# A change to a kernel

A Trainium2 kernel in raw Bass. Each change is traced through the code before it is run; then its result is given, and at the end why.

## The inputs

The reference program's inputs, by name, type and shape:

~~~text
x: float32 [64, 128, 384]
adj: int32 [64, 128, 128]
L0_gnn_W1: float32 [384, 384]
L0_gnn_b1: float32 [384]
L0_gnn_W2: float32 [384, 384]
L0_gnn_b2: float32 [384]
L0_gnn_W3: float32 [384, 384]
L0_gnn_b3: float32 [384]
L0_gnn_W4: float32 [384, 384]
L0_gnn_b4: float32 [384]
L0_ffn_weight_t: int8 [384, 384]
L0_ffn_bias: float32 [384]
~~~

## The kernel

This version passes the check below. Parts that the changes do not touch are left out, as marked.

~~~python
from contextlib import ExitStack
import concourse.bass as bass
from concourse import mybir
ALU = mybir.AluOpType
ACT = mybir.ActivationFunctionType
AX = mybir.AxisListType
F32 = mybir.dt.float32
F16 = mybir.dt.float16
BF16 = mybir.dt.bfloat16
I32 = mybir.dt.int32
U32 = mybir.dt.uint32
EPS = 1e-5
SCALE = 28.0
NEG = -1e9
KEEP = 3e38
ACT_SCALE = 0.02
EFF_SCALE = ACT_SCALE * 0.01
MAGIC = 1.5 * 2.0**23
XS = 16.0
PS = 4096.0
DIA, NOSELF, PRIOR = range(3)
BY_Y, BY_A, BY_V = range(3)
TINY = 1e-20
class Step:
    def __init__(self, eng, value, peeled):
        self.value = value
        self.peeled = peeled
        self.plus = {k: max(0, value + k) if peeled else value + k for k in (-2, -1, 0, 1, 2)}
        if not peeled:
            for k in self.plus:
                eng.compute_val(self.plus[k])
    def __add__(self, k):
        return self.plus[k]
    def __sub__(self, k):
        return self.plus[-k]
def build(nc, x, adj, W1, b1, W2, b2, W3, b3, W4, b4, Wq, bias, out):
    B, P, D = x.shape
    G = 4
    NG = B // G
    C = D // P
    Y2 = D + 1
    assert P == 128 and D % P == 0 and B % (2 * G) == 0 and D < 512
    with ExitStack() as ctx:
        def sb(name, shape, dt=F32):
            return ctx.enter_context(nc.sbuf_tensor(name, shape, dt))
        def sem(name):
            return ctx.enter_context(nc.semaphore(name))
        def sems(name, n):
            return [sem(f"{name}{i}") for i in range(n)]
        ps = ctx.enter_context(nc.psum_tensor("ps", [P, 8, 512], F32))
# ... lines 51 to 57 left out
        s_bank = ps[:, 3, :]
        w_in = sb("w_in", [P, 4, C, D + 1])
        wq_in = sb("wq_in", [P, C, D // 4], I32)
        wq = sb("wq", [P, C, D], BF16)
# ... lines 62 to 65 left out
        w4t = sb("w4t", [P, C, D])
        a32 = sb("a32", [P, C, D + 1])
        c32 = sb("c32", [P, D + 1])
        c_col = sb("c_col", [P, C])
        c_diag = sb("c_diag", [P, C, P])
        b3w4 = sb("b3w4", [P, D])
        y32 = sb("y32", [P, C, 2 * D])
        a_hi = sb("a_hi", [P, C, D], F16)
        a_lo = sb("a_lo", [P, C, D], F16)
        yw_hi = sb("yw_hi", [P, C, 2 * D + 2], F16)
        yw_lo = sb("yw_lo", [P, C, 2 * D + 2], F16)
        ident = sb("ident", [P, P])
        ident16 = sb("ident16", [P, P], F16)
        identb = sb("identb", [P, P], BF16)
        wmax = sb("wmax", [P, 3 * C + 2])
        wmax_all = sb("wmax_all", [P, 3 * C + 2])
        top = sb("top", [P, 3])
        pow2 = sb("pow2", [P, 3])
        rpow2 = sb("rpow2", [P, 3])
        w_scale = sb("w_scale", [P, 3])
        r_k = sb("r_k", [P, 1])
        beta_s = sb("beta_s", [P, 1])
# ... lines 88 to 123 left out
        ex = sb("ex", [P, 3, G, P])
        esum = sb("esum", [P, 3, G])
        rsum = sb("rsum", [P, 3, G])
        rr = sb("rr", [P, G])
        u = sb("u", [P, G, P])
        fexp = sb("fexp", [P, G, P])
        f2 = sb("f2", [P, G, P])
        fsum = sb("fsum", [P, G])
        rf = sb("rf", [P, G])
        fn = sb("fn", [P, G, P])
        pn = sb("pn", [P, G, P])
        f_hl = sb("f_hl", [P, 2, G, P], F16)
        ft_hl = sb("ft_hl", [P, 2, G, P], F16)
        pt_hi = sb("pt_hi", [P, G * P], F16)
        pt_lo = sb("pt_lo", [P, G * P], F16)
        gt_hi = sb("gt_hi", [P, G * P], F16)
        gt_lo = sb("gt_lo", [P, G * P], F16)
        x1 = sb("x1", [P, 2, G, D])
        st2 = sb("st2", [P, G, 6])
        mv2 = sb("mv2", [P, G, 2])
        ve2 = sb("ve2", [P, G])
        rs2 = sb("rs2", [P, G])
        mr2 = sb("mr2", [P, G])
        nm2 = sb("nm2", [P, G])
        xq = sb("xq", [P, G, D], BF16)
        xqt = sb("xqt", [P, G, C, P], BF16)
        flat_w = w_in[:].rearrange("p n c d -> p (n c d)")
        o_t = flat_w[:, 0:2 * G * D].rearrange("p (s g d) -> p s g d", s=2, g=G)
        v2 = flat_w[:, 2 * G * D:3 * G * D].rearrange("p (g d) -> p g d", g=G)
        w_loaded = sems("w_loaded", 4)
        b9_loaded = sem("b9_loaded")
        b_loaded = sem("b_loaded")
        wq_loaded = sem("wq_loaded")
        ident_zero = sem("ident_zero")
        ident_ready = sem("ident_ready")
        ident_cast = sem("ident_cast")
        wq_ready = sem("wq_ready")
        bwide_ready = sem("bwide_ready")
        prep_pe = sem("prep_pe")
        prep_sb = sem("prep_sb")
        prep_chain = sem("prep_chain")
        y_max_ready = sem("y_max_ready")
        y_max_shared = sem("y_max_shared")
        y_scale_ready = sem("y_scale_ready")
        yw_hi_ready = sem("yw_hi_ready")
        yw_ready = sem("yw_ready")
        a_max_ready = sem("a_max_ready")
        a_max_shared = sem("a_max_shared")
        v_ready = sem("v_ready")
        scales_ready = sem("scales_ready")
        a_hi_ready = sem("a_hi_ready")
        a_ready = sem("a_ready")
        b34_ready = sem("b34_ready")
        x_loaded = sems("x_loaded", 2)
        adj_loaded = sems("adj_loaded", 2)
        stored = sems("stored", 2)
        st1_done, mv1_done, ve1_done, rs1_done, mr1_done, nm1_done = (
            sem(n) for n in ("st1_done", "mv1_done", "ve1_done", "rs1_done", "mr1_done", "nm1_done"))
        xn_done = sem("xn_done")
        xb_done = sem("xb_done")
        xt_ps = sems("xt_ps", C)
        xt_hi_done = sems("xt_hi_done", C)
        xt_lo_done = sems("xt_lo_done", C)
        y_ps = sems("y_ps", 2 * G)
        y_hi_done = sems("y_hi_done", 2 * G)
        y_lo_done = sems("y_lo_done", 2 * G)
        q_ps = sems("q_ps", C)
        q_hi_done = sems("q_hi_done", C)
        q_lo_done = sems("q_lo_done", C)
        s_ps = sem("s_ps")
        keep_done = sem("keep_done")
# ... lines 195 to 200 left out
        pbias_done = sem("pbias_done")
        ex_done = sems("ex_done", 3)
        rsum_done = sem("rsum_done")
        rsum2_done = sem("rsum2_done")
# ... lines 205 to 220 left out
        gt_lo_done = sem("gt_lo_done")
        o_ps = sems("o_ps", G)
        x1_done = sems("x1_done", G)
        st2_done = sem("st2_done")
        mv2_done = sem("mv2_done")
# ... lines 226 to 229 left out
        xq_done = sem("xq_done")
        xqt_ps = sems("xqt_ps", 2)
        xqt_done = sems("xqt_done", 2)
        z_ps = sems("z_ps", G)
        x1b_done = sem("x1b_done")
        out_done = sems("out_done", G)
        x_dram = x.rearrange("(k g) n d -> k n g d", g=G)
        adj_dram = adj.rearrange("(k g) n m -> k n g m", g=G)
        out_dram = out.rearrange("(k g) n d -> k n g d", g=G)
        def steps(eng, step):
            for t in range(4):
                step(Step(eng, t, True), t % 2, t >= 1, t >= 2)
            with eng.Fori(0, (NG - 6) // 2) as i:
                for half in (0, 1):
                    step(Step(eng, 2 * i + (4 + half), False), half, True, True)
            step(Step(eng, NG - 2, True), NG % 2, True, True)
        def last(eng):
            return [Step(eng, NG + k, True) for k in (-1, 0, 1)]
        def slot_count(t, half, ahead):
            odd = (half + ahead) % 2
            if t.peeled:
                return 16 * ((t.value + ahead - odd) // 2 + 1)
            return (t.value + (ahead - odd + 2)) * 8
        block = ctx.enter_context(nc.Block())
        @block.sync
        def _(sp):
            def load(t, half, ahead):
                g, slot = t.value + ahead, (half + ahead) % 2
                sp.dma_start(x_t[:, slot], x_dram[g] if isinstance(g, int) else
                             x_dram[bass.ds(g, 1)].rearrange("k n g d -> (k n) g d")
                             ).then_inc(x_loaded[slot], 16)
                sp.dma_start(adj_t[:, slot], adj_dram[g] if isinstance(g, int) else
                             adj_dram[bass.ds(g, 1)].rearrange("k n g m -> (k n) g m")
                             ).then_inc(adj_loaded[slot], 16)
            first = Step(sp, 0, True)
            for n, w in ((3, W4), (2, W3), (1, W2), (0, W1)):
                sp.dma_start(w_in[:, n, :, 0:D], w.rearrange("(c p) d -> p c d", p=P)
                             ).then_inc(w_loaded[n], 16)
            load(first, 0, 0)
            load(first, 0, 1)
            sp.dma_start(wq_in[:], Wq.rearrange("(c p) m -> p c m", p=P)).then_inc(wq_loaded, 16)
            def step(t, half, b, c):
                if not (t.peeled and t.value + 2 >= NG):
                    sp.wait_ge(xb_done, t + 1)
                    sp.wait_ge(keep_done, t + 1)
                    sp.wait_ge(masked_done, t + 1)
                    load(t, half, 2)
                if c:
                    g = t.value - 2
                    for i in range(G):
                        sp.wait_ge(out_done[i], t - 1)
                    dst = out_dram[g] if isinstance(g, int) else \
                        out_dram[bass.ds(g, 1)].rearrange("k n g d -> (k n) g d")
                    sp.dma_start(dst, o_t[:, half]).then_inc(stored[half], 16)
            def finish():
                for g in (NG - 3, NG - 2):
                    for i in range(G):
                        sp.wait_ge(out_done[i], g + 1)
                    sp.dma_start(out_dram[g], o_t[:, g % 2]).then_inc(stored[g % 2], 16)
                for i in range(G):
                    sp.wait_ge(out_done[i], NG)
                    sp.dma_start(out_dram[NG - 1, :, i], o_t[:, 1, i]).then_inc(stored[1], 16)
                sp.wait_ge(stored[0], 16 * (NG // 2))
                sp.wait_ge(stored[1], 16 * (NG // 2 + G - 1))
            steps(sp, step)
            finish()
        @block.tensor
        def _(pe):
            def prep():
                bank = [0]
                def take():
                    i = bank[0]
                    if i >= 8:
                        pe.wait_ge(prep_sb, i - 7)
                    bank[0] += 1
                    return ps[:, i % 8, :]
                def summed(acc, width, stationary, moving):
                    for k in range(C):
                        mm = pe.matmul(acc[:, 0:width], stationary(k), moving(k),
                                       start=(k == 0), stop=(k == C - 1))
                    mm.then_inc(prep_pe, 1)
                pe.wait_ge(ident_ready, 1)
                for n in (3, 2):
                    pe.wait_ge(w_loaded[n], 16)
                    for i in range(C):
                        acc = take()
                        for k in range(C):
                            mm = pe.transpose(acc[:, P * k:P * (k + 1)],
                                              w_in[:, n, k, P * i:P * (i + 1)], ident[:])
                        mm.then_inc(prep_pe, 1)
                pe.wait_ge(b9_loaded, 16 * 3)
                pe.transpose(take()[:, 0:3 * C], b9[:], ident[0:3 * C, 0:3 * C]).then_inc(prep_pe, 1)
                pe.wait_ge(prep_sb, C)
                for i in range(C):
                    summed(take(), D, lambda k: w_in[:, 2, k, P * i:P * (i + 1)], lambda k: w4t[:, k, :])
                pe.wait_ge(w_loaded[0], 16)
                pe.wait_ge(w_loaded[1], 16)
                pe.wait_ge(prep_sb, 2 * C + 1)
                for i in range(C):
                    summed(take(), D + 1, lambda k: w_in[:, 0, k, P * i:P * (i + 1)],
                           lambda k: w_in[:, 1, k, :])
                pe.wait_ge(bwide_ready, 2)
                summed(take(), D + 1, lambda k: bwide[:, 0, k, :], lambda k: w_in[:, 1, k, :])
                pe.wait_ge(prep_sb, 2 + 3 * C)
                transposes_x(Step(pe, -1, True), False)
                summed(take(), D, lambda k: bwide[:, 1, k, :], lambda k: w4t[:, k, :])
                pe.wait_ge(prep_sb, 3 + 4 * C)
                pe.wait_ge(yw_ready, 1)
                pe.wait_ge(ident_cast, 1)
            def product(acc, pairs, opens=True, closes=True):
                for n, (st, mv) in enumerate(pairs):
                    mm = pe.matmul(acc, st, mv, start=(opens and n == 0), stop=(closes and n == len(pairs) - 1))
                return mm
            def transpose_x(chunk):
                for i in range(G):
                    mm = pe.transpose(xt_bank[chunk][:, P * i:P * (i + 1)],
                                      xn[:, i, P * chunk:P * (chunk + 1)], ident[:])
                mm.then_inc(xt_ps[chunk], 1)
            def y_unit(half, n):
                i, second = divmod(n, 2)
                lo, hi = (D, D + Y2) if second else (0, D)
                cols, rows = slice(lo, hi), slice(P * i, P * (i + 1))
                pairs = []
                for k in range(C):
                    pairs += [(xt_hi[:, half, k, rows], yw_hi[:, k, cols]),
                              (xt_hi[:, half, k, rows], yw_lo[:, k, cols]),
                              (xt_lo[:, half, k, rows], yw_hi[:, k, cols])]
                product(ring_w[n % 4][:, 0:hi - lo], pairs).then_inc(y_ps[n], 1)
            def q_unit(half, j):
                cols = slice(P * j, P * (j + 1))
                pairs = []
                for k in range(C):
                    pairs += [(a_hi[:, k, cols], xt_hi[:, half, k, :]), (a_hi[:, k, cols], xt_lo[:, half, k, :]),
                              (a_lo[:, k, cols], xt_hi[:, half, k, :])]
                product(q_bank[j], pairs).then_inc(q_ps[j], 1)
            def z_unit(i):
                product(ring_w[i][:, 0:D], [(xqt[:, i, k, :], wq[:, k, :]) for k in range(C)]
                        ).then_inc(z_ps[i], 1)
            def o_pairs(half, i):
                rows = slice(P * i, P * (i + 1))
                ys = 1 - half
                one, two = slice(0, D), slice(D, 2 * D)
                return ([(ft_hl[:, 0, i, :], y_hi[:, ys, i, one]), (ft_hl[:, 0, i, :], y_lo[:, ys, i, one]),
                         (ft_hl[:, 1, i, :], y_hi[:, ys, i, one])],
                        [(gt_hi[:, rows], y_hi[:, ys, i, two]), (gt_hi[:, rows], y_lo[:, ys, i, two]),
                         (gt_lo[:, rows], y_hi[:, ys, i, two])])
            def o_unit(half, i):
                f_pairs, pf_pairs = o_pairs(half, i)
                product(ring_w[i][:, 0:D], f_pairs + pf_pairs).then_inc(o_ps[i], 1)
            def transposes_x(t, b):
                pe.wait_ge(xn_done, t + 2)
                pe.wait_ge(ft_done, t + 0)
                transpose_x(0)
                pe.wait_ge(q_lo_done[1], t + 1)
                transpose_x(1)
                if b:
                    pe.wait_ge(gt_lo_done, t + 0)
                else:
                    pe.wait_ge(q_lo_done[0], t + 1)
                transpose_x(2)
            def quantised_t(h):
                for i in range(2):
                    for k in range(C):
                        mm = pe.transpose(u_bank[h][:, P * (C * i + k):P * (C * i + k + 1)],
                                          xq[:, 2 * h + i, P * k:P * (k + 1)], identb[:])
                mm.then_inc(xqt_ps[h], 1)
            def p_t(t, late=0):
                pe.wait_ge(pn_done, t + 0)
                for i in range(G):
                    mm = pe.transpose(pt_bank[late][:, P * i:P * (i + 1)], pn[:, i, :], ident[:])
                mm.then_inc(pt_ps, 1)
            def f_t(t, late=0):
                pe.wait_ge(f_lo_done, t + 0)
                for h in range(2):
                    for i in range(G):
                        mm = pe.transpose(ft_bank[late][:, P * (G * h + i):P * (G * h + i + 1)],
                                          f_hl[:, h, i, :], ident16[:])
                mm.then_inc(ft_ps, 1)
            def pf_t(t, late=0):
                pe.wait_ge(pt_lo_done, t + 0)
                for i in range(G):
                    rows = slice(P * i, P * (i + 1))
                    mm = product(gt_bank[late][:, rows], [
                        (f_hl[:, 0, i, :], pt_hi[:, rows]), (f_hl[:, 0, i, :], pt_lo[:, rows]),
                        (f_hl[:, 1, i, :], pt_hi[:, rows])])
                mm.then_inc(gt_ps, 1)
            def scores(t, half):
                pe.wait_ge(q_lo_done[2], t + 1)
                for i in range(G):
                    rows = slice(P * i, P * (i + 1))
                    pairs = []
                    for k in range(C):
                        pairs += [(q_hi[:, k, rows], xt_hi[:, half, k, rows]),
                                  (q_hi[:, k, rows], xt_lo[:, half, k, rows]),
                                  (q_lo[:, k, rows], xt_hi[:, half, k, rows])]
                    mm = product(s_bank[:, rows], pairs)
                mm.then_inc(s_ps, 1)
            def ys_and_q0(t, half, b, c):
                first = t.peeled and t.value == 0
# ... lines 429 to 451 left out
            def z_units(t, units):
                for n in units:
                    pe.wait_ge(xqt_done[n // 2], t - 1)
                    pe.wait_ge(y_lo_done[4 + n], t + 1)
                    z_unit(n)
            def o_units(t, half, c):
                pe.wait_ge(ft_done, t + 0)
                pe.wait_ge(gt_lo_done, t + 0)
                pe.wait_ge(y_lo_done[2 * G - 1], t + 0)
                for n in range(G):
                    if c:
                        pe.wait_ge(out_done[n], t - 1)
                    else:
                        pe.wait_ge(y_lo_done[4 + n], t + 1)
                    o_unit(half, n)
# ... lines 467 to 489 left out
            def finish():
                t, t1, t2 = last(pe)
                ys_and_q0(t, 1, True, True)
                pe.wait_ge(xqt_done[1], t - 1)
                q_unit(1, 1)
# ... lines 495 to 502 left out
                pf_t(t, 1)
                o_units(t, 1, False)
                for n in range(G):
                    if n == G // 2:
# ... lines 507 to 516 left out
                for n in range(G):
                    pe.wait_ge(out_done[n], t1 - 2)
                    product(ring_w[n][:, 0:D], o_pairs(0, n)[0], closes=False)
                pe.wait_ge(gt_lo_done, t1 + 0)
                for n in range(G):
                    product(ring_w[n][:, 0:D], o_pairs(0, n)[1], opens=False).then_inc(o_ps[n], 1)
                pe.wait_ge(xq_done, t1 - 1)
                quantised_t(0)
                quantised_t(1)
                for n in range(G):
                    pe.wait_ge(xqt_done[n // 2], t1 - 1)
                    pe.wait_ge(x1_done[n], t1 + 0)
                    z_unit(n)
                for h in range(2):
                    pe.wait_ge(xq_done, t2 - 1 + h)
                    quantised_t(h)
                    for n in (2 * h, 2 * h + 1):
                        pe.wait_ge(xqt_done[h], t2 - 1)
                        pe.wait_ge(out_done[n], t2 - 2)
                        z_unit(n)
            prep()
            steps(pe, step)
            finish()
        @block.scalar
        def _(act):
            for n, row in enumerate((b1, b2, b3)):
                act.dma_start(b9[C * n:C * (n + 1), :], row.rearrange("(c p) -> c p", p=P)
                              ).then_inc(b9_loaded, 16)
            for n, row in enumerate((b3, b4, bias)):
                act.dma_start(brow[:, n, :], row.rearrange("(a d) -> a d", a=1).to_broadcast([P, D])
                              ).then_inc(b_loaded, 16)
            def prep():
                n = [0]
                def copy(dst, last=True):
                    acc = ps[:, n[0] % 8, 0:dst.shape[-1]]
                    act.wait_ge(prep_pe, n[0] + 1)
                    n[0] += 1
                    nc.scalar.activation(dst, acc, ACT.Copy).then_inc(prep_sb, 1)
                for i in range(C):
                    copy(w4t[:, i])
                for i in range(C):
                    copy(y32[:, i, 0:D])
                act.wait_ge(w_loaded[1], 16)
                act.wait_ge(prep_pe, 2 * C + 1)
                nc.scalar.activation(w_in[:, 1, :, D], ps[:, 2 * C, C:2 * C], ACT.Copy)
                copy(bcol[:].rearrange("p n c -> p (n c)"))
                for i in range(C):
                    copy(y32[:, i, D:2 * D])
                act.wait_ge(y_scale_ready, 1)
                for i in range(C):
                    nc.scalar.activation(yw_hi[:, i, 0:2 * D], y32[:, i], ACT.Copy,
                                         scale=w_scale[:, BY_Y:BY_Y + 1]).then_inc(yw_hi_ready, 1)
                for i in range(C):
                    copy(a32[:, i])
                copy(c32[:])
                xt_high(Step(act, -1, True), 1)
                copy(b3w4[:])
                act.wait_ge(scales_ready, 1)
                nc.scalar.activation(a_hi[:], a32[:, :, 0:D], ACT.Copy,
                                     scale=w_scale[:, BY_A:BY_A + 1]).then_inc(a_hi_ready, 1)
                act.wait_ge(wq_loaded, 16)
                nc.scalar.activation(
                    wq[:].rearrange("p c d -> p (c d)"),
                    wq_in[:].rearrange("p c d -> p (c d)").bitcast(mybir.dt.int8), ACT.Copy
                    ).then_inc(wq_ready, 1)
            def bounds(t, half):
                act.wait_ge(keep_done, t + 1)
                act.wait_ge(scores_read, t + 0)
                nc.scalar.activation(bound[:, 0], keep0[:, half], ACT.Identity, bias=neg_s[:], scale=KEEP)
                nc.scalar.activation(bound[:, 1], keep1[:], ACT.Identity, bias=neg_s[:],
                                     scale=KEEP).then_inc(bound_done, 1)
            def y_high(t, half, n):
                i, second = divmod(n, 2)
                lo, hi = (D, D + Y2) if second else (0, D)
                act.wait_ge(y_ps[n], t + 1)
                nc.scalar.activation(y_hi[:, half, i, lo:hi], ring_w[n % 4][:, 0:hi - lo],
                                     ACT.Copy).then_inc(y_hi_done[n], 1)
            def exps(t, kind):
                for i in range(G):
                    ins = nc.scalar.activation(ex[:, kind, i], masked[:, kind, i], ACT.Exp,
                                               bias=ebias[:, kind, i:i + 1], scale=k_att[:],
                                               accum_out=esum[:, kind, i:i + 1])
                ins.then_inc(ex_done[kind], 1)
            def exps_att(t, kind):
                act.wait_ge(ebias_done, t + 0)
                act.wait_ge((u_done, None, pn_done)[kind and 2], t - 1)
                act.wait_ge((rsum2_done, None, rsum_done)[kind and 2], t - 1)
                exps(t, kind)
            def xt_high(t, half):
                act.wait_ge(s_ps, t + 0)
                for k in range(C):
                    act.wait_ge(xt_ps[k], t + 2)
                    nc.scalar.activation(xt_hi[:, 1 - half, k, :], xt_bank[k], ACT.Copy
                                         ).then_inc(xt_hi_done[k], 1)
            def q_high(t, j):
                act.wait_ge(q_ps[j], t + 1)
                if j == 0:
                    act.wait_ge(s_ps, t + 0)
                nc.scalar.activation(q_hi[:, j, :], q_bank[j], ACT.Identity,
                                     bias=c_s[:, j:j + 1]).then_inc(q_hi_done[j], 1)
            def exp_fused(t):
                act.wait_ge(u_done, t + 0)
                act.wait_ge(rr_done, t + 0)
                act.wait_ge(f2_done, t - 1)
                for i in range(G):
                    ins = nc.scalar.activation(fexp[:, i], u[:, i], ACT.Exp, scale=rr[:, i:i + 1])
                ins.then_inc(fexp_done, 1)
            def exp_prior(t):
                act.wait_ge(pbias_done, t + 1)
                act.wait_ge(u_done, t + 0)
                act.wait_ge(rsum2_done, t + 0)
                exps(t, PRIOR)
            def norm50(half, graphs, closes=True):
                for i in graphs:
                    ins = nc.scalar.activation(v2[:, i], x1[:, half, i], ACT.Identity,
                                               bias=nm2[:, i:i + 1], scale=rs2[:, i:i + 1])
                if closes:
                    ins.then_inc(v2_done, 1)
            def quantised_sb(t):
                act.wait_ge(z_ps[G - 1], t - 2)
                for h in range(2):
                    act.wait_ge(xqt_ps[h], t - 1)
                    nc.scalar.activation(
                        xqt[:, 2 * h:2 * h + 2].rearrange("p g c m -> p (g c m)"),
                        u_bank[h][:, 0:2 * D], ACT.Copy).then_inc(xqt_done[h], 1)
            def f_high(t):
                act.wait_ge(fn_done, t + 0)
                act.wait_ge(gt_ps, t - 1)
                act.wait_ge(ft_ps, t - 1)
                nc.scalar.activation(f_hl[:, 0], fn[:], ACT.Copy, scale=PS).then_inc(f_hi_done, 1)
            def p_t_high(t, late=0):
                act.wait_ge(pt_ps, t + 0)
                nc.scalar.activation(pt_hi[:], pt_bank[late], ACT.Copy, scale=PS).then_inc(pt_hi_done, 1)
            def f_t_sb(t, late=0):
                act.wait_ge(ft_ps, t + 0)
                act.wait_ge(o_ps[G - 1], t - 1)
                nc.scalar.activation(ft_hl[:].rearrange("p h g m -> p (h g m)"),
                                     ft_bank[late], ACT.Copy).then_inc(ft_done, 1)
            def pf_t_high(t, late=0):
                act.wait_ge(gt_ps, t + 0)
                nc.scalar.activation(gt_hi[:], gt_bank[late], ACT.Copy, scale=1.0 / PS
                                     ).then_inc(gt_hi_done, 1)
            def to_q0(t, half, b, c):
# ... lines 660 to 684 left out
            def step(t, half, b, c):
                to_q0(t, half, b, c)
                if b:
                    p_t_high(t)
                    f_t_sb(t)
                q_high(t, 1)
                if b:
                    pf_t_high(t)
                q_high(t, 2)
                xt_high(t, half)
                exp_prior(t)
            def finish():
                t, t1, t2 = last(act)
                to_q0(t, 1, True, True)
                q_high(t, 1)
                q_high(t, 2)
# ... lines 701 to 710 left out
                act.wait_ge(xq_done, t1 - 2)
                norm50(0, (0, 1), False)
                f_t_sb(t1, 1)
                pf_t_high(t1, 1)
# ... lines 715 to 723 left out
            finish()
        @block.vector
        def _(dve):
            chained = [0]
            def chain(ins):
                chained[0] += 1
                ins.then_inc(prep_chain, 1)
                dve.wait_ge(prep_chain, chained[0])
            def stats1(t, half, ahead, i):
                if i == 0:
                    dve.wait_ge(nm1_done, t + ahead)
                    dve.wait_ge(x_loaded[(half + ahead) % 2], slot_count(t, half, ahead))
                ins = nc.vector.bn_stats(st1[:, i], x_t[:, (half + ahead) % 2, i])
                if i == G - 1:
                    ins.then_inc(st1_done, 1)
            def means1(t, ahead):
                dve.wait_ge(ident_ready, 1)
                dve.wait_ge(st1_done, t + (ahead + 1))
                for i in range(G):
                    ins = nc.vector.bn_aggr(mv1[:, i], st1[:, i])
                ins.then_inc(mv1_done, 1)
            def keeps(t, half):
                dve.wait_ge(adj_loaded[half], slot_count(t, half, 0))
                dve.wait_ge(bound_done, t + 0)
                nc.vector.tensor_scalar(keep0[:, half], adj_t[:, half], 0.0, None, ALU.not_equal)
                nc.vector.tensor_scalar(keep1[:], adj_t[:, half], 1.0, None, ALU.not_equal
                                        ).then_inc(keep_done, 1)
            def prep():
                chain(nc.vector.memset(mhalf[:], -0.5))
                dve.wait_ge(ident_ready, 1)
                nc.vector.tensor_copy(ident16[:], ident[:])
                nc.vector.tensor_copy(identb[:], ident[:]).then_inc(ident_cast, 1)
                def greatest(n, src):
                    return nc.vector.tensor_reduce(wmax[:, n:n + 1], src, AX.X, ALU.max,
                                                   apply_absolute_value=True)
                for i in range(C):
                    dve.wait_ge(prep_sb, C + 1 + i)
                    greatest(i, y32[:, i, 0:D])
                dve.wait_ge(prep_sb, 2 * C + 1)
                for n, src in enumerate((0, 2)):
                    nc.vector.tensor_copy(bwide[:, n], bcol[:, src].rearrange("p (c o) -> p c o", o=1)
                                          .to_broadcast([P, C, P])).then_inc(bwide_ready, 1)
                first = Step(dve, 0, True)
                for i in range(G):
                    stats1(first, 0, 0, i)
                means1(first, 0)
                for i in range(C):
                    dve.wait_ge(prep_sb, 2 + 2 * C + i)
                    ins = greatest(C + i, y32[:, i, D:2 * D])
                ins.then_inc(y_max_ready, 1)
                def scales(lo, hi):
                    chain(nc.vector.tensor_scalar(top[:, lo:hi], top[:, lo:hi], TINY, None, ALU.max))
                    chain(nc.vector.tensor_scalar(pow2[:, lo:hi].bitcast(U32), top[:, lo:hi].bitcast(U32),
                                                  0x7F800000, None, ALU.bitwise_and))
                    chain(nc.vector.reciprocal(rpow2[:, lo:hi], pow2[:, lo:hi]))
                    return nc.vector.tensor_scalar(w_scale[:, lo:hi], rpow2[:, lo:hi], 4.0, None, ALU.mult)
                dve.wait_ge(y_max_shared, 1)
                chain(nc.vector.tensor_reduce(top[:, BY_Y:BY_Y + 1], wmax_all[:, 0:2 * C], AX.X, ALU.max))
                scales(BY_Y, BY_Y + 1).then_inc(y_scale_ready, 1)
                for i in range(C):
                    dve.wait_ge(yw_hi_ready, i + 1)
                    ins = nc.vector.scalar_tensor_tensor(
                        yw_lo[:, i, 0:2 * D], y32[:, i], w_scale[:, BY_Y:BY_Y + 1], yw_hi[:, i, 0:2 * D],
                        ALU.mult, ALU.subtract)
                ins.then_inc(yw_ready, 1)
                for i in range(C):
                    dve.wait_ge(prep_sb, 2 + 3 * C + i)
                    greatest(2 * C + i, a32[:, i, 0:D])
                greatest(3 * C + 1, a32[:, :, D])
                dve.wait_ge(prep_sb, 2 + 4 * C)
                greatest(3 * C, c32[:, 0:D]).then_inc(a_max_ready, 1)
                xt_low(Step(dve, -1, True), 1)
                dve.wait_ge(a_max_shared, 1)
                nc.vector.tensor_copy(top[:, BY_V:BY_V + 1], wmax_all[:, 3 * C + 1:3 * C + 2])
                chain(nc.vector.tensor_reduce(top[:, BY_A:BY_A + 1], wmax_all[:, 2 * C:3 * C + 1], AX.X,
                                              ALU.max))
                chain(scales(BY_A, BY_V + 1))
                pow_a, rpow_a = pow2[:, BY_A:BY_A + 1], rpow2[:, BY_A:BY_A + 1]
                scale_a, scale_v = w_scale[:, BY_A:BY_A + 1], w_scale[:, BY_V:BY_V + 1]
                chain(nc.vector.tensor_scalar(yw_hi[:, :, 2 * D], a32[:, :, D], scale_v, None, ALU.mult))
                nc.vector.scalar_tensor_tensor(yw_lo[:, :, 2 * D], a32[:, :, D], scale_v,
                                               yw_hi[:, :, 2 * D], ALU.mult, ALU.subtract
                                               ).then_inc(v_ready, 1)
                chain(nc.vector.tensor_tensor(c_diag[:], c32[:, 0:D].rearrange("p (c m) -> p c m", c=C),
                                              ident[:].rearrange("p (o m) -> p o m", o=1)
                                              .to_broadcast([P, C, P]), ALU.mult))
                chain(nc.vector.tensor_reduce(c_col[:], c_diag[:], AX.X, ALU.add))
                units = SCALE * XS * XS * 4.0
                nc.vector.tensor_scalar(r_k[:], pow2[:, BY_V:BY_V + 1], rpow_a, XS, ALU.mult, ALU.mult)
                nc.vector.tensor_scalar(k_att[:], pow_a, 1.0 / units, None, ALU.mult)
                nc.vector.tensor_scalar(k_neg[:], pow_a, -1.0 / units, None, ALU.mult)
                nc.vector.tensor_scalar(neg_s[:], rpow_a, NEG * units, None, ALU.mult)
                nc.vector.tensor_scalar(six_s[:], rpow_a, 6.0 * units, None, ALU.mult)
                nc.vector.tensor_scalar(k_out[:], pow2[:, BY_Y:BY_Y + 1], 1.0 / (4.0 * XS * PS), None, ALU.mult)
                nc.vector.tensor_scalar(beta_s[:], c32[:, D:D + 1], scale_a, XS * XS, ALU.mult, ALU.mult)
                nc.vector.tensor_scalar(c_s[:], c_col[:], scale_a, XS, ALU.mult, ALU.mult
                                        ).then_inc(scales_ready, 1)
                dve.wait_ge(prep_sb, 3 + 4 * C)
                dve.wait_ge(b_loaded, 16 * 3)
                chain(nc.vector.tensor_tensor(b34[:], b3w4[:], brow[:, 0, :], ALU.add))
                nc.vector.tensor_tensor(b34[:], b34[:], brow[:, 1, :], ALU.add).then_inc(b34_ready, 1)
                dve.wait_ge(a_hi_ready, 1)
                nc.vector.scalar_tensor_tensor(a_lo[:], a32[:, :, 0:D], scale_a, a_hi[:],
                                               ALU.mult, ALU.subtract).then_inc(a_ready, 1)
                dve.wait_ge(scales_ready, 1)
            def y_low(t, half, n):
                i, second = divmod(n, 2)
                lo, hi = (D, D + Y2) if second else (0, D)
                dve.wait_ge(y_hi_done[n], t + 1)
                nc.vector.tensor_tensor(y_lo[:, half, i, lo:hi], ring_w[n % 4][:, 0:hi - lo],
                                        y_hi[:, half, i, lo:hi], ALU.subtract).then_inc(y_lo_done[n], 1)
            def final(t, half, n):
                dve.wait_ge(z_ps[n], t - 1)
                nc.vector.scalar_tensor_tensor(o_t[:, half, n], ring_w[n][:, 0:D], EFF_SCALE,
                                               o_t[:, half, n], ALU.mult, ALU.add).then_inc(out_done[n], 1)
            def x1_rows(t, half, n):
                dve.wait_ge(o_ps[n], t + 0)
                nc.vector.scalar_tensor_tensor(x1[:, 1 - half, n], ring_w[n][:, 0:D], k_out[:],
                                               xb[:, 1 - half, n], ALU.mult, ALU.add).then_inc(x1_done[n], 1)
            def row_stats(t, prev, n, closes=False):
                dve.wait_ge(x1_done[n], t + 0)
                ins = nc.vector.bn_stats(st2[:, n], x1[:, prev, n])
                if closes:
                    ins.then_inc(st2_done, 1)
            def q_low(t, j):
                dve.wait_ge(q_hi_done[j], t + 1)
                nc.vector.scalar_tensor_tensor(q_lo[:, j, :], q_bank[j], c_s[:, j:j + 1],
                                               q_hi[:, j, :], ALU.add, ALU.subtract).then_inc(q_lo_done[j], 1)
            def xt_low(t, half):
                for k in range(C):
                    dve.wait_ge(xt_hi_done[k], t + 2)
                    nc.vector.tensor_tensor(xt_lo[:, 1 - half, k, :], xt_bank[k],
                                            xt_hi[:, 1 - half, k, :], ALU.subtract
                                            ).then_inc(xt_lo_done[k], 1)
# ... lines 858 to 883 left out
            def prior(t, half):
                dve.wait_ge(bound_done, t + 1)
                dve.wait_ge(ex_done[PRIOR], t + 0)
                nc.vector.scalar_tensor_tensor(masked[:, PRIOR], adj_t[:, half], six_s[:], bound[:, 0],
                                               ALU.mult, ALU.min).then_inc(masked_done, 1)
                dve.wait_ge(masked_done, t + 1)
                nc.vector.tensor_reduce(mx_prior[:], masked[:, PRIOR], AX.X, ALU.max
                                        ).then_inc(mx_prior_done, 1)
                dve.wait_ge(mx_prior_done, t + 1)
                nc.vector.tensor_scalar(allm[:], mx_prior[:], neg_s[:], None, ALU.is_le)
                nc.vector.tensor_scalar(ebias[:, PRIOR], mx_prior[:], k_neg[:], None, ALU.mult
                                        ).then_inc(pbias_done, 1)
            def clip(graphs):
                lo, hi = graphs
                nc.vector.tensor_scalar(v2[:, lo:hi], v2[:, lo:hi], 127.0, -128.0, ALU.min, ALU.max
                                        ).then_inc(vc_done, 1)
            def quantise(graphs):
                lo, hi = graphs
                nc.vector.tensor_scalar(xq[:, lo:hi], v2[:, lo:hi], MAGIC, -MAGIC, ALU.add, ALU.add
                                        ).then_inc(xq_done, 1)
            def sums_dia_prior(t):
                dve.wait_ge(ex_done[DIA], t + 0)
                dve.wait_ge(ex_done[PRIOR], t + 0)
                dve.wait_ge(fexp_done, t - 1)
                nc.vector.reciprocal(rsum[:, DIA], esum[:, DIA])
                nc.vector.reciprocal(rsum[:, PRIOR], esum[:, PRIOR]).then_inc(rsum2_done, 1)
            def sums_product(t):
                dve.wait_ge(rsum2_done, t + 0)
                nc.vector.tensor_tensor(rr[:], rsum[:, DIA], rsum[:, PRIOR], ALU.mult).then_inc(rr_done, 1)
            def sums_noself(t):
                dve.wait_ge(ex_done[NOSELF], t + 0)
                dve.wait_ge(pn_done, t - 1)
                nc.vector.reciprocal(rsum[:, NOSELF], esum[:, NOSELF]).then_inc(rsum_done, 1)
            def fusion(t, prev):
                dve.wait_ge(fexp_done, t + 0)
                dve.wait_ge(fn_done, t - 1)
                for i in range(G):
                    ins = nc.vector.scalar_tensor_tensor(f2[:, i], keep0[:, prev, i], allm[:, i:i + 1],
                                                         fexp[:, i], ALU.max, ALU.mult,
                                                         accum_out=fsum[:, i:i + 1])
                ins.then_inc(f2_done, 1)
                dve.wait_ge(f2_done, t + 0)
                nc.vector.reciprocal(rf[:], fsum[:]).then_inc(rf_done, 1)
            def f_low(t):
                dve.wait_ge(f_hi_done, t + 0)
                nc.vector.scalar_tensor_tensor(f_hl[:, 1], fn[:], PS, f_hl[:, 0], ALU.mult,
                                               ALU.subtract).then_inc(f_lo_done, 1)
            def p_t_low(t, late=0):
                dve.wait_ge(pt_hi_done, t + 0)
                nc.vector.scalar_tensor_tensor(pt_lo[:], pt_bank[late], PS, pt_hi[:], ALU.mult,
                                               ALU.subtract).then_inc(pt_lo_done, 1)
            def pf_t_low(t, late=0):
                dve.wait_ge(gt_hi_done, t + 0)
                nc.vector.scalar_tensor_tensor(gt_lo[:], gt_bank[late], 1.0 / PS, gt_hi[:], ALU.mult,
                                               ALU.subtract).then_inc(gt_lo_done, 1)
            def means2(count, graphs):
                dve.wait_ge(ident_ready, 1)
                dve.wait_ge(st2_done, count)
                for i in graphs:
                    ins = nc.vector.bn_aggr(mv2[:, i], st2[:, i])
                ins.then_inc(mv2_done, 1)
# ... lines 945 to 985 left out
            def step(t, half, b, c):
                prev = 1 - half
                to_q0(t, half, b, c, True)
                if c:
                    dve.wait_ge(x1b_done, t - 1)
# ... lines 991 to 1001 left out
                q_low(t, 2)
                xt_low(t, half)
                if b:
                    dve.wait_ge(xb_done, t + 0)
# ... lines 1006 to 1013 left out
                    row_stats(t, prev, 2)
                    row_stats(t, prev, 3, True)
                    means2(t + 0, range(G))
            def finish():
                t, t1, t2 = last(dve)
                to_q0(t, 1, True, True, False)
                prior(t, 1)
                q_low(t, 1)
# ... lines 1022 to 1037 left out
                sums_noself(t1)
                row_stats(t, 0, 3, True)
                means2(t + 0, range(G))
                fusion(t1, 1)
# ... lines 1042 to 1058 left out
                row_stats(t1, 1, 0)
                row_stats(t1, 1, 1, True)
                means2(t1 + 0, (0, 1))
                x1_rows(t1, 0, 2)
                x1_rows(t1, 0, 3)
                row_stats(t1, 1, 2)
                row_stats(t1, 1, 3, True)
                means2(t1 + 1, (2, 3))
                for h in range(2):
# ... lines 1068 to 1082 left out
        def _(pool):
            nc.gpsimd.memset(ident[:], 0.0).then_inc(ident_zero, 1)
            pool.wait_ge(ident_zero, 1)
            nc.gpsimd.affine_select(out=ident[:], in_=ident[:], compare_op=ALU.not_equal, fill=1.0, base=0,
                                    pattern=[[-1, P]], channel_multiplier=1).then_inc(ident_ready, 1)
            def norm_coefficients(mv, ve, rs, mr, nm, mv_done, ve_done, rs_done, mr_done, nm_done, scale,
                                  count, graphs=(0, G)):
                cols = slice(*graphs)
                pool.wait_ge(ident_ready, 1)
                pool.wait_ge(mv_done, count)
                nc.gpsimd.tensor_scalar(ve[:, cols], mv[:, cols, 1], scale**-2, EPS * scale**-2, ALU.mult, ALU.add
                                        ).then_inc(ve_done, 1)
                pool.wait_ge(ve_done, count)
                nc.gpsimd.tensor_tensor(rs[:, cols], ve[:, cols], mhalf[:, cols], ALU.pow).then_inc(rs_done, 1)
                pool.wait_ge(rs_done, count)
                nc.gpsimd.tensor_tensor(mr[:, cols], mv[:, cols, 0], rs[:, cols], ALU.mult).then_inc(mr_done, 1)
                pool.wait_ge(ident_ready, 1)
                pool.wait_ge(mr_done, count)
                nc.gpsimd.tensor_scalar(nm[:, cols], mr[:, cols], -1.0, 0.0, ALU.mult, ALU.add).then_inc(nm_done, 1)
            def coefficients1(t, ahead):
                norm_coefficients(mv1, ve1, rs1, mr1, nm1, mv1_done, ve1_done, rs1_done, mr1_done, nm1_done, XS,
                                  t + (ahead + 1))
            def normalise(t, half, ahead):
                pool.wait_ge(ident_ready, 1)
                pool.wait_ge(nm1_done, t + (ahead + 1))
                for k in range(C):
                    pool.wait_ge(xt_ps[k], t + ahead)
                for i in range(G):
                    ins = nc.gpsimd.tensor_scalar(xn[:, i], x_t[:, (half + ahead) % 2, i], rs1[:, i:i + 1],
                                                  nm1[:, i:i + 1], ALU.mult, ALU.add)
                ins.then_inc(xn_done, 1)
            def coefficients2(t, count, graphs):
                pool.wait_ge(ident_ready, 1)
                pool.wait_ge(v2_done, t - 2)
                norm_coefficients(mv2, ve2, rs2, mr2, nm2, mv2_done, ve2_done, rs2_done, mr2_done, nm2_done,
                                  1.0 / ACT_SCALE, count, graphs)
            def x1_bias(half, graphs):
                lo, hi = graphs
                nc.gpsimd.tensor_tensor(
                    o_t[:, half, lo:hi], x1[:, half, lo:hi], brow[:, 2, :].rearrange("p (o d) -> p o d", o=1)
                    .to_broadcast([P, hi - lo, D]), ALU.add).then_inc(x1b_done, 1)
            def exps_product(t):
                pool.wait_ge(ex_done[DIA], t + 0)
                pool.wait_ge(ex_done[PRIOR], t + 0)
                pool.wait_ge(fexp_done, t - 1)
                nc.gpsimd.tensor_tensor(u[:], ex[:, DIA], ex[:, PRIOR], ALU.mult).then_inc(u_done, 1)
            def p_norm(t):
                pool.wait_ge(rsum_done, t + 0)
                pool.wait_ge(pt_ps, t - 1)
                nc.gpsimd.tensor_tensor(pn[:], ex[:, NOSELF], rsum[:, NOSELF].rearrange("p (g o) -> p g o", o=1)
                                        .to_broadcast([P, G, P]), ALU.mult).then_inc(pn_done, 1)
            def f_norm(t):
                pool.wait_ge(rf_done, t + 0)
                pool.wait_ge(f_lo_done, t - 1)
                nc.gpsimd.tensor_tensor(fn[:], f2[:], rf[:].rearrange("p (g o) -> p g o", o=1)
                                        .to_broadcast([P, G, P]), ALU.mult).then_inc(fn_done, 1)
            def x_bias(t, half):
                for n in range(G):
                    pool.wait_ge(x1_done[n], t - 1)
                nc.gpsimd.tensor_tensor(
                    xb[:, half], x_t[:, half], b34[:].rearrange("p (o d) -> p o d", o=1)
                    .to_broadcast([P, G, D]), ALU.add).then_inc(xb_done, 1)
            def to_f(t, half, b, c):
                if c:
                    coefficients2(t, t - 1, (0, G))
                    if not (t.peeled and t.value < 4):
                        pool.wait_ge(stored[half], slot_count(t, half, -4))
                    x1_bias(half, (0, G))
                if b:
                    exps_product(t)
                    p_norm(t)
                    f_norm(t)
            def step(t, half, b, c):
                to_f(t, half, b, c)
                coefficients1(t, 1)
                normalise(t, half, 1)
                x_bias(t, half)
            def finish():
                t, t1, t2 = last(pool)
                to_f(t, 1, True, True)
                x_bias(t, 1)
                exps_product(t1)
# ... lines 1165 to 1174 left out
            pool.wait_ge(prep_chain, 1)
            coefficients1(Step(pool, 0, True), 0)
            pool.wait_ge(y_max_ready, 1)
            nc.gpsimd.partition_all_reduce(wmax_all[:, 0:2 * C], wmax[:, 0:2 * C], P,
                                           bass.bass_isa.ReduceOp.max).then_inc(y_max_shared, 1)
            normalise(Step(pool, 0, True), 0, 0)
            pool.wait_ge(a_max_ready, 1)
            nc.gpsimd.partition_all_reduce(wmax_all[:, 2 * C:], wmax[:, 2 * C:], P,
# ... lines 1183 to 1186 left out
_INS = ['x', 'adj', 'L0_gnn_W1', 'L0_gnn_b1', 'L0_gnn_W2', 'L0_gnn_b2', 'L0_gnn_W3', 'L0_gnn_b3',
        'L0_gnn_W4', 'L0_gnn_b4', 'L0_ffn_weight_t', 'L0_ffn_bias']
def kernel(**inputs):
    import numpy as np
    import concourse.bacc as bacc
    from concourse.bass_utils import run_bass_kernel_spmd
    nc = bacc.Bacc("TRN2", target_bir_lowering=False, num_devices=1)
    arrays, args = {}, []
    for name in _INS:
# ... lines 1196 to 1199 left out
        args.append(nc.dram_tensor(name, a.shape, mybir.dt.from_np(a.dtype), kind="ExternalInput").ap())
    args.append(nc.dram_tensor("out", arrays["x"].shape, F32, kind="ExternalOutput").ap())
# ... lines 1202 to 1205 left out
~~~

## The check

Each version is built for the chip and then run in the instruction-level simulator with its race detector on. The run must end, and the outputs must be finite and agree with the reference within bounds. A version can fail by a data race, a semaphore race, a deadlock, NaN or inf, wrong values, a read of memory that it has not written, or a refusal by the build. The simulator fills memory that was never written with NaN and refuses most reads of bytes that still belong to an earlier tile.

## Change 1, to the kernel above

~~~diff
--- before.py
+++ after.py
@@ -150,7 +150,8 @@
         flat_w = w_in[:].rearrange("p n c d -> p (n c d)")
         o_t = flat_w[:, 0:2 * G * D].rearrange("p (s g d) -> p s g d", s=2, g=G)
         v2 = flat_w[:, 2 * G * D:3 * G * D].rearrange("p (g d) -> p g d", g=G)
-        w_loaded = sems("w_loaded", 4)
+        w_loaded = sems("w_loaded", 2)
+        w_piece_loaded = sems("w_piece_loaded", 2 * C)
         b9_loaded = sem("b9_loaded")
         b_loaded = sem("b_loaded")
         wq_loaded = sem("wq_loaded")
@@ -262,7 +263,11 @@
                              adj_dram[bass.ds(g, 1)].rearrange("k n g m -> (k n) g m")
                              ).then_inc(adj_loaded[slot], 16)
             first = Step(sp, 0, True)
-            for n, w in ((3, W4), (2, W3), (1, W2), (0, W1)):
+            for n, w in ((3, W4), (2, W3)):
+                for k in range(C):
+                    sp.dma_start(w_in[:, n, k, 0:D], w[P * k:P * (k + 1), :]
+                                 ).then_inc(w_piece_loaded[C * (n - 2) + k], 16)
+            for n, w in ((1, W2), (0, W1)):
                 sp.dma_start(w_in[:, n, :, 0:D], w.rearrange("(c p) d -> p c d", p=P)
                              ).then_inc(w_loaded[n], 16)
             load(first, 0, 0)
@@ -310,13 +315,14 @@
                     mm.then_inc(prep_pe, 1)
                 pe.wait_ge(ident_ready, 1)
                 for n in (3, 2):
-                    pe.wait_ge(w_loaded[n], 16)
-                    for i in range(C):
-                        acc = take()
-                        for k in range(C):
-                            mm = pe.transpose(acc[:, P * k:P * (k + 1)],
+                    accs = [take() for i in range(C)]
+                    for k in range(C):
+                        pe.wait_ge(w_piece_loaded[C * (n - 2) + k], 16)
+                        for i in range(C):
+                            mm = pe.transpose(accs[i][:, P * k:P * (k + 1)],
                                               w_in[:, n, k, P * i:P * (i + 1)], ident[:])
-                        mm.then_inc(prep_pe, 1)
+                            if k == C - 1:
+                                mm.then_inc(prep_pe, 1)
                 pe.wait_ge(b9_loaded, 16 * 3)
                 pe.transpose(take()[:, 0:3 * C], b9[:], ident[0:3 * C, 0:3 * C]).then_inc(prep_pe, 1)
                 pe.wait_ge(prep_sb, C)
@@ -328,10 +334,10 @@
                 for i in range(C):
                     summed(take(), D + 1, lambda k: w_in[:, 0, k, P * i:P * (i + 1)],
                            lambda k: w_in[:, 1, k, :])
+                pe.wait_ge(prep_sb, 2 + 3 * C)
+                transposes_x(Step(pe, -1, True), False)
                 pe.wait_ge(bwide_ready, 2)
                 summed(take(), D + 1, lambda k: bwide[:, 0, k, :], lambda k: w_in[:, 1, k, :])
-                pe.wait_ge(prep_sb, 2 + 3 * C)
-                transposes_x(Step(pe, -1, True), False)
                 summed(take(), D, lambda k: bwide[:, 1, k, :], lambda k: w4t[:, k, :])
                 pe.wait_ge(prep_sb, 3 + 4 * C)
                 pe.wait_ge(yw_ready, 1)
@@ -552,6 +558,9 @@
                     act.wait_ge(prep_pe, n[0] + 1)
                     n[0] += 1
                     nc.scalar.activation(dst, acc, ACT.Copy).then_inc(prep_sb, 1)
+                act.wait_ge(ident_ready, 1)
+                nc.scalar.activation(ident16[:], ident[:], ACT.Copy)
+                nc.scalar.activation(identb[:], ident[:], ACT.Copy).then_inc(ident_cast, 1)
                 for i in range(C):
                     copy(w4t[:, i])
                 for i in range(C):
@@ -568,17 +577,17 @@
                                          scale=w_scale[:, BY_Y:BY_Y + 1]).then_inc(yw_hi_ready, 1)
                 for i in range(C):
                     copy(a32[:, i])
+                xt_high(Step(act, -1, True), 1)
                 copy(c32[:])
-                xt_high(Step(act, -1, True), 1)
                 copy(b3w4[:])
-                act.wait_ge(scales_ready, 1)
-                nc.scalar.activation(a_hi[:], a32[:, :, 0:D], ACT.Copy,
-                                     scale=w_scale[:, BY_A:BY_A + 1]).then_inc(a_hi_ready, 1)
                 act.wait_ge(wq_loaded, 16)
                 nc.scalar.activation(
                     wq[:].rearrange("p c d -> p (c d)"),
                     wq_in[:].rearrange("p c d -> p (c d)").bitcast(mybir.dt.int8), ACT.Copy
                     ).then_inc(wq_ready, 1)
+                act.wait_ge(scales_ready, 1)
+                nc.scalar.activation(a_hi[:], a32[:, :, 0:D], ACT.Copy,
+                                     scale=w_scale[:, BY_A:BY_A + 1]).then_inc(a_hi_ready, 1)
             def bounds(t, half):
                 act.wait_ge(keep_done, t + 1)
                 act.wait_ge(scores_read, t + 0)
@@ -750,9 +759,6 @@
                                         ).then_inc(keep_done, 1)
             def prep():
                 chain(nc.vector.memset(mhalf[:], -0.5))
-                dve.wait_ge(ident_ready, 1)
-                nc.vector.tensor_copy(ident16[:], ident[:])
-                nc.vector.tensor_copy(identb[:], ident[:]).then_inc(ident_cast, 1)
                 def greatest(n, src):
                     return nc.vector.tensor_reduce(wmax[:, n:n + 1], src, AX.X, ALU.max,
                                                    apply_absolute_value=True)
@@ -790,9 +796,9 @@
                     dve.wait_ge(prep_sb, 2 + 3 * C + i)
                     greatest(2 * C + i, a32[:, i, 0:D])
                 greatest(3 * C + 1, a32[:, :, D])
+                xt_low(Step(dve, -1, True), 1)
                 dve.wait_ge(prep_sb, 2 + 4 * C)
                 greatest(3 * C, c32[:, 0:D]).then_inc(a_max_ready, 1)
-                xt_low(Step(dve, -1, True), 1)
                 dve.wait_ge(a_max_shared, 1)
                 nc.vector.tensor_copy(top[:, BY_V:BY_V + 1], wmax_all[:, 3 * C + 1:3 * C + 2])
                 chain(nc.vector.tensor_reduce(top[:, BY_A:BY_A + 1], wmax_all[:, 2 * C:3 * C + 1], AX.X,
~~~

### Trace

1. The hunks, in order:
   - Hunk 1: `w_loaded` shrinks from 4 semaphores to 2, and `w_piece_loaded` adds 2*C.
   - Hunk 2: SP loads W4 and W3 as C row-block DMAs each, into `w_in[:, n, k, 0:D]`, with semaphore index `C*(n-2)+k`.
   - Hunk 3: PE takes C banks first, then transposes with k outermost. The increment is now on the k == C-1 transpose of each i.
   - Hunk 4: `transposes_x(Step(pe,-1))` and its `prep_sb` wait move ahead of the c32 product.
   - Hunk 5: ACT now makes `ident16` and `identb`.
   - Hunk 6: ACT does `xt_high` before `copy(c32[:])`, and builds `wq` before `a_hi`.
   - Hunk 7: DVE loses the identity casts and the first `ident_ready` wait.
   - Hunk 8: DVE does `xt_low` before the c32 maximum.

2. Constants. `transposes_x` uses chunks 0, 1 and 2 and `scores` waits on `q_lo_done[2]`, so C = 3; with P = 128, D = 384.

3. Piece semaphores. For n=3 the indices are 3, 4, 5; for n=2 they are 0, 1, 2. Six semaphores exist, each with one DMA of +16 and one wait of 16. Separate semaphores per DMA avoid the shared-count hazard the Trainium skill gives on its DMA page. The printed users of `w_loaded` are indices 0 and 1 only (PE, and ACT's `w_loaded[1]`). The count grows by four, and the printed declarations come to under the 256 on the core, of which some are reserved.

4. Do pieces cover the old bytes? `w[P*k:P*(k+1), :]` is row p of chunk k, the same element that `(c p) d -> p c d` put at `[p, k, d]`. The later `summed` with `w_in[:, 2, k, ...]` is on PE, which has by then waited on pieces 0 to 2 of W3. Column D of slot 1 is still written by ACT. The `o_t` and `v2` aliases of `w_in` come much later, after PE has consumed every piece.

5. PE takes. n=3 gets indices 0–2 (banks 0–2), n=2 gets 3–5 (banks 3–5), b9 gets 6. None reaches 8, so `take()` waits for nothing. At k=0 transposes go to banks 0, 1, 2, columns 0:128; at k=1 columns 128:256; at k=2 columns 256:384, with increments 1, 2, 3 in order of i. Could ACT read bank 0 while PE still writes it? `copy(w4t[:, 0])` waits for `prep_pe` 1, raised by the last transpose into bank 0; after that PE writes only other banks until index 8. Index 8 waits `prep_sb` 1, so bank 0 has been emptied. Matmuls complete in program order by the Trainium skill's TensorE page, so counts map to banks. Transposes into disjoint columns overwrite and never accumulate, so interleaving three banks loses nothing.

6. Copy order against product order. PE increments: 1–3 W4, 4–6 W3, 7 b9, 8–10 W3·W4, 11–13 a32, 14 c32, 15 b3w4. ACT copies: w4t 1–3, y32 4–6, bcol 7, y32 second half 8–10, a32 11–13, c32 14, b3w4 15. `transposes_x` raises `xt_ps`, not `prep_pe`, so neither numbering moves.

7. Which banks does `xt_bank` use? Its definition is in the left-out lines 51 to 57. Does the new order depend on it? The passing version wrote the transposes once `prep_sb` reached 11. At that point index 11 (bank 3), 12 (bank 4) and 13 (bank 5) could still be uncopied, so those were excluded. The b3w4 product (index 14, bank 6) followed with no wait on the xt readers, which excludes bank 6. That leaves 0, 1, 2, 7, last copied at `prep_sb` 9, 10, 11 and 8, all covered by the retained wait of 11. The c32 product now runs in bank 5 and b3w4 in bank 6 while ACT and DVE read xt banks. These are disjoint, so no collision arises.

8. Does the new PE order close a cycle? PE waits `prep_sb` 11, then `xn_done` 1. The other waits in `transposes_x` at t=-1 clamp to 0. `xn_done` needs Pool: `coefficients1` (DVE `means1`), `y_max_ready` (DVE after `prep_sb` 10), then `normalise`. `prep_sb` 11 needs ACT past `y_scale_ready`, which needs `y_max_shared`, issued by Pool before `normalise`. None of these asks for c32. The chain stays open.

9. ACT next: `xt_high` waits `xt_ps[k]` 1, now issued before c32 on PE; then `copy(c32[:])` waits `prep_pe` 14, which PE reaches after the transposes and `bwide_ready` 2. Had only one engine been swapped there might be a cycle, but PE and ACT agree. DVE: `greatest` on a32 needs 11–13, `xt_low` needs `xt_hi_done` 1, then `prep_sb` 14 = 2+4C for c32. ACT's `xt_high` waits on nothing from DVE's later work. Pool's `a_max_ready` wait is after `normalise`. All four engines advance.

10. `wq` before `a_hi`. ACT waits `wq_loaded`, whose DMA SP issues with no wait ahead of it. Then `scales_ready`, which DVE raises without needing `wq` or `a_hi`; DVE waits `a_hi_ready` only afterwards. `a_hi` still reads `w_scale` and `a32` behind `scales_ready`.

11. Casts on ACT. `act.wait_ge(ident_ready, 1)` follows Pool's `affine_select`; SBUF fp32 in, fp16 and bf16 out are legal, and 0 and 1 are exact. Only the second activation increments `ident_cast`. Does that cover `ident16`? The Trainium skill makes ScalarE strict FIFO, which by itself speaks of order in the queue; but the kernel relies on just this form in `bounds`, where `bound[:, 0]` has no increment and `bound_done` on the next ACT instruction releases a DVE read. The PE wait on `ident_cast` is kept at the end of `prep`.

12. The removed DVE wait. DVE still reads `ident` in `c_diag`. Is it ordered? `means1(first, 0)` opens with `dve.wait_ge(ident_ready, 1)` and runs earlier in `prep`, so that read remains ordered. No other printed DVE line before it reads `ident`.

13. End of prep. PE waits `prep_sb` 15, which now still follows `xt_high` on ACT. `xt_low` runs earlier than before and raises the same `xt_lo_done`. The waits in `ys_and_q0` are partly left out, but the increments they could use are unchanged in number.

14. Weighing: the riskiest new access is the c32 product running beside the reads of the xt banks. It is closed by `pe.wait_ge(prep_sb, 2 + 3 * C)` together with bank 5 lying outside the possible xt banks. The moved waits agree on PE, ACT and DVE, and no fault stands. The forecast is a pass, with residual doubt in the unseen bank table.

Verdict before the run: it passes the check (chance of passing: 90 in 100).

### Result

The version passed the check.

## Why change 1 passed

A near version failed with a semaphore race:

~~~text
SemaphoreRace: PE (I-189) waits for semaphore $103 w_loaded3 >= 16, which can be met by SP (I-52) (incremented it to 16) and also by SP (I-54) (incremented it to 48): on hardware the wait may pass after either.
~~~

From that version to this one (the hunks that bear on the fault; 4 others are left out):

~~~diff
--- before.py
+++ after.py
@@ -151,5 +151,6 @@
         o_t = flat_w[:, 0:2 * G * D].rearrange("p (s g d) -> p s g d", s=2, g=G)
         v2 = flat_w[:, 2 * G * D:3 * G * D].rearrange("p (g d) -> p g d", g=G)
-        w_loaded = sems("w_loaded", 4)
+        w_loaded = sems("w_loaded", 2)
+        w_piece_loaded = sems("w_piece_loaded", 2 * C)
         b9_loaded = sem("b9_loaded")
         b_loaded = sem("b_loaded")
@@ -265,5 +266,6 @@
             for n, w in ((3, W4), (2, W3)):
                 for k in range(C):
-                    sp.dma_start(w_in[:, n, k, 0:D], w[P * k:P * (k + 1), :]).then_inc(w_loaded[n], 16)
+                    sp.dma_start(w_in[:, n, k, 0:D], w[P * k:P * (k + 1), :]
+                                 ).then_inc(w_piece_loaded[C * (n - 2) + k], 16)
             for n, w in ((1, W2), (0, W1)):
                 sp.dma_start(w_in[:, n, :, 0:D], w.rearrange("(c p) d -> p c d", p=P)
@@ -316,5 +318,5 @@
                     accs = [take() for i in range(C)]
                     for k in range(C):
-                        pe.wait_ge(w_loaded[n], 16 * (k + 1))
+                        pe.wait_ge(w_piece_loaded[C * (n - 2) + k], 16)
                         for i in range(C):
                             mm = pe.transpose(accs[i][:, P * k:P * (k + 1)],
~~~

The riskiest place is the split weight load. W4 and W3 now each arrive as C DMAs, and PE starts transposing after the first piece. What keeps it right is one semaphore per DMA: `.then_inc(w_piece_loaded[C * (n - 2) + k], 16)` on SP, matched by `pe.wait_ge(w_piece_loaded[C * (n - 2) + k], 16)`. Each semaphore gets one increment of 16 and one waited value, so the wait names one piece only.

The near version put all three W4 pieces on `w_loaded[n]` and waited `16 * (k + 1)`. The message names that semaphore: `w_loaded3 >= 16` could be met by I-52, which brought it to 16, and by I-54, which brought it to 48. The last piece's DMA may therefore satisfy the wait meant for the first. The deciding rule is in the message and in the Trainium skill's DMA page: a DMA's +16 is made of separate engine completions, the writes of DMAs in flight are unordered, and a count they share does not, short of their total, say whose data landed. The four other hunks are left out above as not bearing on the fault, and the message names only `w_loaded3`.

The reordered preparation also holds: PE and ACT both moved the x transposes ahead of c32, and `pe.wait_ge(prep_sb, 2 + 3 * C)` still precedes them.

On a chip. No chip run of this version is shown, and a pass in the simulator leaves that open.

The trace in hindsight. The forecast was right. Step 3 decided it: six semaphores, one DMA and one wait each, with the shared-count hazard named; the near version's failure is that hazard. Step 12's "No other printed DVE line before it reads `ident`" holds, and `means1(first, 0)` waits `ident_ready` before `c_diag`. Step 7 infers the xt banks from the passing order because the bank table is left out; the pass settles the doubt for the simulator only. Step 13 rests partly on the left-out `ys_and_q0`. Step 11 leans on the passing `bounds` pattern for an increment on the second of two ACT instructions; the run accepted it.

To carry over. When one DMA is split into pieces so that a consumer can start early, check that each piece has its own semaphore, or that its increment is ordered after the wait for the earlier pieces or after their increments, because rising thresholds on a count shared by unordered pieces do not identify which piece landed.
